# A change to a kernel

A Trainium2 kernel in raw Bass. Each change is traced through the code before it is run; then its result is given, and at the end why.

## The inputs

From the reference program:

~~~python
kernel_name = 'mk_perceiver_d2_seqx_r4_3e1d93'
~~~

The reference program's inputs, by name, type and shape:

~~~text
x: float32 [2, 64, 1024]
ctx_4096: float32 [2, 1024, 1024]
L0_xattn_x1_scale: float32 [1]
L0_xattn_x1_zp: float32 [1]
L0_xattn_x2_scale: float32 [1]
L0_xattn_x2_zp: float32 [1]
L0_attn_W_in: float32 [4096, 1024]
L0_attn_conv_w: float32 [2048, 4]
L0_attn_conv_b: float32 [2048]
L0_attn_Wx: float32 [96, 2048]
L0_attn_dt_ln_w: float32 [64]
L0_attn_b_ln_w: float32 [16]
L0_attn_c_ln_w: float32 [16]
L0_attn_Wdt: float32 [2048, 64]
L0_attn_dt_bias: float32 [2048]
L0_attn_A: float32 [2048, 16]
L0_attn_D_param: float32 [2048]
L0_attn_W_out: float32 [1024, 2048]
L0_ffn_W_base: float32 [1024, 1024]
L0_ffn_b_base: float32 [1024]
L0_ffn_W_router: float32 [8, 1024]
L0_ffn_A: float32 [8, 16, 1024]
L0_ffn_B: float32 [8, 1024, 16]
L1_xattn_Wq: float32 [1024, 1024]
L1_xattn_bq: float32 [1024]
L1_xattn_Wk: float32 [1024, 1024]
L1_xattn_bk: float32 [1024]
L1_attn_Wq: float32 [1024, 1024]
L1_attn_Wk: float32 [1024, 256]
L1_attn_Wv: float32 [1024, 256]
L1_attn_Wo: float32 [1024, 1024]
L1_ffn_up: float32 [16, 64, 256]
L1_ffn_down: float32 [16, 256, 64]
L1_ffn_perm: int32 [1024]
~~~

## The kernel

This version passes the check below. Parts that the changes do not touch are left out, as marked.

~~~python
from contextlib import ExitStack
import concourse.bass as bass
from concourse import mybir
ALU = mybir.AluOpType
ACT = mybir.ActivationFunctionType
AX = mybir.AxisListType.X
F32 = mybir.dt.float32
BF16 = mybir.dt.bfloat16
F32R = mybir.dt.float32r
I32 = mybir.dt.int32
P = 128
B, L = 2, 64
D = 1024
KT = D // P
UK = 4
UN = 512
UNIT = UK * UN
SPARE = 2
SLOTS = 7
LN_EPS = 1e-5
DI = 2048
DT = DI // P
NS = 16
R = 64
CK = 4
NB = 2 * DI // UN
SSM = R + 2 * NS
RMS_EPS = 1e-6
GD = UN // P
NG = DT // GD
HN = NS // 2
STEPS = 2 * DT
SUMS = 6
DIRECT = 2
DVE_TIMES_C = (7, 15, 23)
Z_AT = (2, 6)
DU_AT = (4, 10, 16)
GATE_AT = (8, 13, 19, 22)
GATE_HALF = 2
NE, RANK = 8, 16
LORA_SCALE = 2.0
XSCALE = 1.0 / 32.0
H, HKV, DH = 32, 8, 32
GQ = H // HKV
ASCALE = float(DH) ** -0.5
MH, MD, MM = 16, 64, 256
ROUND = 1.5 * 2.0 ** 23
QMAX = 255.0
QMID = 128.0
# ... lines 50 to 63 left out
def perceiver(nc, dram, out):
# ... lines 65 to 70 left out
    with ExitStack() as stack:
        def sb(name, shape, dtype=F32):
            return stack.enter_context(nc.sbuf_tensor(name, shape, dtype))
        def sem(name):
            return stack.enter_context(nc.semaphore(name))
# ... lines 76 to 78 left out
        hT = sb("hT", [P, KT, P])
        ident = sb("ident", [P, P])
        small = sb("small", [P, 640])
        with nc.sbuf_tensor("arena_halves", [P, 24576], F32R) as arena_r:
            pass
        arena = sb("arena", [P, 24576])
        rounded = sb("rounded", [P, 4 * DI], F32R)
        split = sb("split", [P, 2, KT, P], F32R)
        b_high = sb("b_high", [P, NS], F32R)
        psum = stack.enter_context(nc.psum_tensor("psum", [P, 8, 512], F32))
        def carve(tile, start, *dims):
            size = 1
            for d in dims:
                size *= d
            ap = tile[:, start:start + size]
            if len(dims) == 2:
                ap = ap.rearrange("p (a b) -> p a b", a=dims[0])
            if len(dims) == 3:
                ap = ap.rearrange("p (a b c) -> p a b c", a=dims[0], b=dims[1])
            return ap
# ... lines 99 to 154 left out
        ident2 = carve(arena, 24320, L)
        proj = carve(arena, 16480, 3, UN)
        tanh = carve(arena, 18016, 2, UN)
        wxT = carve(arena, 19040, DT, SSM)
        wdtT = carve(arena, 20576, DI)
        a_par = carve(arena, 22624, DT, NS)
        ssm = carve(arena, 22880, SSM)
        rms_junk = carve(arena, 22976, R)
        dtT = carve(arena, 23040, P)
        half_ones = carve(arena, 23168, P)
        bd_high = rounded[:, 0:NS * L].rearrange("p (n t) -> p n t", n=NS)
        bd_low = rounded[:, DI:DI + NS * L].rearrange("p (n t) -> p n t", n=NS)
        du_high = rounded[:, 2 * DI:3 * DI]
        du_low = rounded[:, 3 * DI:4 * DI]
        sg_high = carve(arena_r, 4192 - UN, DT, P)
        sg_low = carve(arena_r, 6240, DT, P)
        unit_halves = [ap.rearrange("p (a k n) -> p a k n", a=2, k=UK) for ap in (
            rounded[:, 0:2 * UNIT], rounded[:, 2 * UNIT:4 * UNIT], arena_r[:, 11392:11392 + 2 * UNIT])]
        w_ar = carve(arena, 0, KT, NE * RANK + NE)
        lora_b = carve(arena, 1088, D)
        bk = carve(arena, 19040, D)
        b_base = carve(arena, 20576, D)
        bq = carve(arena, 21600, D)
        lora_g = carve(arena, 23296, NE, RANK)
        lora_gT = carve(arena, 23424, P)
        above = carve(arena, 23552, NE, NE)
        ties = carve(arena, 23616, NE, NE)
        ring_more = carve(arena, 7168, UNIT)
        ring_spare = carve(arena, 11392, SPARE, UNIT)
        xq = carve(arena, 0, D)
        xq_split = carve(arena_r, 4096, 2, KT * P).rearrange("p a (k t) -> p a k t", k=KT)
        xk = carve(arena, 2048, D)
        xkT = carve(arena, 3072, KT, P)
        prob = carve(arena, 4096, D)
        probT = carve(arena, 5120, KT, P)
        junk = carve(arena, 1024, D)
        rope_c = carve(arena, 0, D)
        rope_s = carve(arena, 1024, D)
        qrot = carve(arena, 2048, D)
        krot = carve(arena, 3072, HKV * DH)
        krep = carve(arena, 3328, HKV, GQ, DH)
        aqT = carve(arena, 4352, KT, P)
        akT = carve(arena, 5376, KT, P)
# ... lines 198 to 216 left out
        bias_in = sem("bias_in")
# ... lines 218 to 221 left out
        unit_used = sem("unit_used")
# ... lines 223 to 229 left out
        h_ready = sem("h_ready")
# ... lines 231 to 233 left out
        hs_high = sem("hs_high")
        hs_low = sem("hs_low")
        hT_sum = sem("hT_sum")
# ... lines 237 to 273 left out
        du_low_ready = sem("du_low_ready")
# ... lines 275 to 277 left out
        cdiag_ready = sem("cdiag_ready")
        c_psum = sem("c_psum")
        c_ready = sem("c_ready")
        c_rest = sem("c_rest")
        dbu_ready = sem("dbu_ready")
        dA_ready = sem("dA_ready")
        scan_done = sem("scan_done")
        prod_ready = sem("prod_ready")
        dve_prod = sem("dve_prod")
        pairs_ready = sem("pairs_ready")
        reduced = sem("reduced")
        yg_ready = sem("yg_ready")
        sg_high_ready = sem("sg_high_ready")
        sg_low_ready = sem("sg_low_ready")
        y_psum = sem("y_psum")
        ar_psum = sem("ar_psum")
        top_ready = sem("top_ready")
        exp_ready = sem("exp_ready")
        g_ready = sem("g_ready")
        gT_psum = sem("gT_psum")
        gT_ready = sem("gT_ready")
        biased = sem("biased")
        base_psum = sem("base_psum")
        xq_psum = sem("xq_psum")
        xq_ready = sem("xq_ready")
        xqT_psum = sem("xqT_psum")
        xs_high = sem("xs_high")
        xs_low = sem("xs_low")
        xk_psum = sem("xk_psum")
        xk_lo = sem("xk_lo")
        xk_hi = sem("xk_hi")
        xkT_psum = sem("xkT_psum")
        xkT_lo = sem("xkT_lo")
        xkT_hi = sem("xkT_hi")
        score_psum = sem("score_psum")
        sbias_ready = sem("sbias_ready")
        prob_ready = sem("prob_ready")
        probT_psum = sem("probT_psum")
        probT_lo = sem("probT_lo")
        probT_hi = sem("probT_hi")
        xatt_psum = sem("xatt_psum")
        kv_psum = sem("kv_psum")
        aq_psum = sem("aq_psum")
# ... lines 321 to 359 left out
        split_done = []
        def uses(*signals, split=False):
            nonlocal middle
            for signal in signals:
                if signal is None:
                    middle += 1
                    signal = (unit_used, middle)
                if split:
                    split_units.append(len(last_use))
                    split_done.append(signal)
                    signal = (unit_low, len(split_done))
                last_use.append(signal)
# ... lines 372 to 375 left out
        for nh in range(2):
            uses(None, (y_psum, nh + 1), split=True)
        uses(None, None, None, None, split=True)
        uses(None, (xq_psum, 1), None, (xq_psum, 2), split=True)
        uses(None, None, (xk_psum, 1), (xk_psum, 2), split=True)
# ... lines 381 to 385 left out
        uses(None, (kv_psum, 1), split=True)
# ... lines 387 to 399 left out
        def place(n):
            if slot_of[n] > SLOTS:
                return ring_spare[:, slot_of[n] - SLOTS - 1, :]
            return ring_more if slot_of[n] == SLOTS else ring[:, slot_of[n], :]
        def before(n):
            return max(m for m in range(n) if slot_of[m] == slot_of[n])
        def slot(n):
            return place(n).rearrange("p (k n) -> p k n", k=UK)
        def arrived(eng, n):
            if n in spare:
                eng.wait_ge(unit_in[SLOTS + 1], 16 * SPARE)
            else:
                eng.wait_ge(unit_in[slot_of[n]], 16 * slot_of[:n + 1].count(slot_of[n]))
        def code_parts(n):
            return (slice(0, UNIT // 2), slice(UNIT // 2, UNIT)) if n == 7 else (slice(0, UNIT),)
        def proj_bank(j):
            return j % 3 if j <= NG else 4
        def turn_bank(j):
            return 3 + j % 2 if j < NG else 5
        def z_bank(g):
            return 6 + g if g < 2 else 5
        def input_bank(s, b):
            return 2 * (s % 2) + b
        def rows_of(b):
            return slice(L * b, L * b + L)
        def wide(ap, count):
            n = ap.shape[1]
            return ap.rearrange("p (u n) -> p u n", u=1).to_broadcast([P, count, n])
        def along(ap, count):
            n = ap.shape[1]
            return ap.rearrange("p (n u) -> p n u", u=1).to_broadcast([P, n, count])
        block = stack.enter_context(nc.Block())
        @block.sync
        def _(sp):
            sp.dma_start(x[:, :], dram["x"]).then_inc(x_in, 16)
            for n, (name, i) in enumerate(units):
                if n == 12:
                    sp.dma_start(small[:, 320:416], dram["chan"]).then_inc(mamba_in, 16)
                    sp.dma_start(rms_w, dram["rms_w"].to_broadcast([P, SSM])).then_inc(mamba_in, 16)
                    sp.dma_start(wxT, dram["wx"]).then_inc(mamba_in, 16)
                    sp.dma_start(wdtT[0:R + 1, :], dram["wdt"]).then_inc(mamba_in, 16)
                    sp.dma_start(a_par, dram["a_par"]).then_inc(mamba_in, 16)
                if n == more:
                    sp.wait_ge(y_psum, 2)
                elif n in spare:
                    sp.wait_ge(*before_spare)
                elif n >= SLOTS:
                    sp.wait_ge(*last_use[before(n)])
                sp.dma_start(place(n), dram[name][i]).then_inc(unit_in[min(slot_of[n], SLOTS + 1)], 16)
            sp.wait_ge(v_ready, 3)
            sp.dma_start(vdup[L:P, 0, :], vdup[0:L, 0, :]).then_inc(vdup_in, 16)
# ... lines 451 to 457 left out
        def _(pool):
            pool.dma_start(small[:, 160:304], dram["tables"]).then_inc(tables_in, 16)
            pool.memset(ident[:, :], 0.0).then_inc(const_zero, 1)
            pool.memset(minus_half, -0.5).then_inc(const_zero, 1)
# ... lines 462 to 466 left out
            def rstd_of(n):
                pool.wait_ge(var_ready, n + 1)
                pool.tensor_tensor(rstd, var_eps, minus_half[:, 0:1], ALU.pow).then_inc(rstd_ready, 1)
# ... lines 470 to 476 left out
            def q(ins):
                q_steps[0] += 1
                ins.then_inc(q_step, 1)
                pool.wait_ge(q_step, q_steps[0])
# ... lines 481 to 497 left out
            def time_by_u(g):
                pool.wait_ge(delta_ready, g + 1)
                v = slice(GD * g, GD * g + GD)
                pool.tensor_tensor(zbuf[:, g, :].rearrange("p (k t) -> p k t", k=GD), delta[:, v, :], uc[:, v, :],
                                   ALU.mult).then_inc(du_ready, 1)
            def states(s):
                return state[:, s % 3, :].rearrange("p (b q) -> p b q", b=B)
            products = 0
            for s in range(STEPS - DIRECT):
                if s in DVE_TIMES_C:
                    pool.wait_ge(dve_prod, DVE_TIMES_C.index(s) + 1)
                else:
                    pool.wait_ge(scan_done, s + 1)
                    if s < 2:
                        pool.wait_ge(c_rest, 3)
                        pool.wait_ge(c_ready, 1)
                    c = cwide[:, HN * P * (s % 2):HN * P * (s % 2) + HN * P]
                    products += 1
                    pool.tensor_tensor(state[:, s % 3, :], state[:, s % 3, :], c, ALU.mult).then_inc(prod_ready, 1)
                    pool.wait_ge(prod_ready, products)
                v = states(s)
                pool.tensor_tensor(v[:, :, L * 4:L * 6], v[:, :, L * 4:L * 6], v[:, :, L * 6:L * 8],
                                   ALU.add).then_inc(pairs_ready, 1)
                if s == 1:
                    time_by_u(1)
                if s in Z_AT:
                    time_by_u(2 + Z_AT.index(s))
            rstd_of(2)
            for half in range(2):
                pool.wait_ge(hs_low, half + 1)
                v = slice(4 * half, 4 * half + 4)
                pool.tensor_tensor(hT[:, v, :], split[:, 0, v, :].bitcast(F32), split[:, 1, v, :].bitcast(F32),
                                   ALU.add).then_inc(hT_sum, 1)
            pool.wait_ge(bias_in, 48)
            pool.wait_ge(h_ready, 6)
            pool.tensor_tensor(x[:, :], x[:, :], b_base, ALU.add).then_inc(biased, 1)
            rstd_of(3)
            pool.wait_ge(y_psum, 2)
            pool.iota(iota, pattern=[[1, D]], base=0, channel_multiplier=0,
                      allow_small_or_imprecise_dtypes=True).then_inc(iota_ready, 1)
            pool.wait_ge(perm_in, 32)
            pool.wait_ge(tables_in, 16)
            pool.tensor_copy(perm_row, permi).then_inc(perm_f, 1)
            pool.tensor_copy(perm_col, perm_coli).then_inc(perm_f, 1)
            pool.wait_ge(perm_f, 2)
            pool.wait_ge(sbias_ready, 1)
            for k in range(KT):
                if k == 5:
                    rstd_of(4)
                pool.tensor_scalar(onehot[:, k, :], perm_row, row_no[:, k:k + 1], None, ALU.is_equal).then_inc(pick_ready, 1)
            for r in range(GQ):
                pool.wait_ge(hmax_ready, r + 1)
                v = aprob[:, r, :, :]
                pool.tensor_tensor(v, v, along(hmax[:, r, :], L), ALU.subtract).then_inc(as_ready, 1)
            rstd_of(5)
        @block.scalar
        def _(act):
            steps = [0]
            def step(ins):
                steps[0] += 1
                ins.then_inc(act_step, 1)
                act.wait_ge(act_step, steps[0])
            act.dma_start(quant, dram["quant"].to_broadcast([P, 4])).then_inc(quant_in, 16)
            act.dma_start(tri, dram["tri"]).then_inc(tri_in, 16)
            act.wait_ge(const_ready, 3)
            step(act.activation(const_warm, const_warm, ACT.Identity))
            act.wait_ge(scales_ready, 1)
            for n in range(8):
                if n == 2:
                    act.wait_ge(q1_ready, 1)
                    act.activation(codes_junk, h[:, :], ACT.Copy, accum_out=q_sum).then_inc(q_summed, 1)
                arrived(act, n)
                for cols in code_parts(n):
                    v = ring[:, slot_of[n], cols]
                    act.activation(v, v, ACT.Identity, bias=quant[:, 3:4], scale=qrec[:, 1:2]).then_inc(ctx_scaled, 1)
            def left_high(turned, count):
                for half in range(2):
                    act.wait_ge(turned, count + half - 1)
                    v = slice(4 * half, 4 * half + 4)
                    act.activation(split[:, 0, v, :], psum[:, 6 + half, :], ACT.Copy).then_inc(hs_high, 1)
            act.wait_ge(hT_psum, 1)
            act.activation(hT[:, 0:4, :], psum[:, 6, :], ACT.Copy).then_inc(hT_lo, 1)
            def proj_copy(j):
                act.wait_ge(proj_psum, j + 1)
                if j >= 3:
                    act.wait_ge(projT_psum, j - 2)
                act.activation(proj[:, j % 3, :], psum[:, proj_bank(j), :], ACT.Copy).then_inc(proj_sb, 1)
            def half_tanh(n):
                act.wait_ge(conv_half, n + 1)
                if n >= 2:
                    act.wait_ge(gated, n - 1)
                v = uc[:, GD * n:GD * n + GD, :].rearrange("p k t -> p (k t)")
                act.activation(tanh[:, n % 2, :], v, ACT.Tanh).then_inc(tanh_ready, 1)
            def gate_tanh(q):
                act.wait_ge(projT_psum, NG + q + 1)
                act.wait_ge(gated, NG + q - 1)
                act.activation(tanh[:, q % 2, :], psum[:, turn_bank(NG + q), :], ACT.Tanh, scale=0.5).then_inc(tanh_ready, 1)
            def softplus_exp(g):
                act.wait_ge(z_psum, g + 1)
                v = delta[:, GD * g:GD * g + GD, :]
                act.activation(v, psum[:, z_bank(g), :].rearrange("p (k t) -> p k t", k=GD), ACT.Abs).then_inc(z_abs, 1)
                act.wait_ge(z_abs, g + 1)
                act.activation(v, v, ACT.Exp, scale=-1.0).then_inc(z_exp, 1)
            def softplus_log(g):
                act.wait_ge(z_exp, g + 1)
                v = delta[:, GD * g:GD * g + GD, :]
                act.activation(v, v, ACT.Ln, bias=1.0).then_inc(softlog, 1)
            def du_copy(g):
                act.wait_ge(duT_psum, g + 1)
                act.activation(du_high[:, UN * g:UN * g + UN], psum[:, 5, :], ACT.Copy).then_inc(du_high_ready, 1)
            def c_copy(c):
                act.wait_ge(c_psum, 2)
                act.activation(cwide[:, UN * c:UN * c + UN], psum[:, c, :], ACT.Copy).then_inc(c_ready, 1)
            def last_tap(g):
                act.wait_ge(projT_read, g + 1)
                for k in range(GD * g, GD * g + GD):
                    last = act.activation(uc[:, k, :].rearrange("p (b t) -> p b t", b=B), uT[:, k, :, CK - 1:], ACT.Identity,
                                          bias=conv_b[:, k:k + 1], scale=conv_w[:, k, CK - 1:CK])
                last.then_inc(first_tap, 1)
# ... lines 617 to 626 left out
            act.wait_ge(const_ready, 5)
            act.activation(dtT[0:R, :], psum[0:R, 5, 128:256], ACT.Copy).then_inc(dtT_ready, 1)
            act.preload_act_table_set("natural_log_exp_and_others")
            def decay(s, between=None):
# ... lines 631 to 653 left out
            def gated_high(g):
                act.wait_ge(yg_ready, g + 1)
                v = slice(GD * g, GD * g + GD)
                act.activation(sg_high[:, v, :], sg[:, v, :], ACT.Copy).then_inc(sg_high_ready, 1)
            def high(m):
                arrived(act, split_units[m])
                if m >= 3:
                    act.wait_ge(*split_done[m - 3])
                if m % 3 == 2 and split_units[m - 3] < spare[0] < split_units[m]:
                    act.wait_ge(*last_use[spare[-1]])
                act.activation(unit_halves[m % 3][:, 0, :, :], slot(split_units[m]), ACT.Copy).then_inc(unit_high, 1)
            for s in range(3, STEPS):
                decay(s)
                if s - 1 in Z_AT:
                    softplus_exp(2 + Z_AT.index(s - 1))
                    softplus_log(2 + Z_AT.index(s - 1))
                if s - 1 in DU_AT:
                    du_copy(DU_AT.index(s - 1) + 1)
                if s == 9:
                    proj_copy(6)
                if s - 1 in GATE_AT:
                    gate_tanh(GATE_AT.index(s - 1))
                if s == 18:
                    proj_copy(7)
                if s == 30:
                    gated_high(GATE_HALF)
                if s == 26:
                    act.wait_ge(du_low_ready, NG)
                    act.wait_ge(gated, 2 * NG)
                    act.dma_start(lora_b, dram["lora_b"]).then_inc(rank_in, 16)
                    act.dma_start(w_ar, dram["w_ar"]).then_inc(rank_in, 16)
                    act.dma_start(permi, dram["perm_row"].to_broadcast([P, D])).then_inc(perm_in, 16)
                    act.dma_start(perm_coli, dram["perm_col"]).then_inc(perm_in, 16)
                    act.dma_start(b_base, dram["b_base"].to_broadcast([P, D])).then_inc(bias_in, 16)
                    act.dma_start(bq, dram["bq"].to_broadcast([P, D])).then_inc(bias_in, 16)
                    act.dma_start(bk, dram["bk"].to_broadcast([P, D])).then_inc(bias_in, 16)
            act.wait_ge(dbu_ready, STEPS)
            high(0)
            high(1)
            gated_high(3)
            for m in range(2, 7):
                high(m)
            left_high(hT_psum, 4)
            high(7)
            high(8)
            act.wait_ge(top_ready, 1)
            act.activation(gate, logit, ACT.Exp, bias=top).then_inc(exp_ready, 1)
            act.wait_ge(gT_psum, 1)
            act.activation(lora_gT, psum[:, 3, 0:P], ACT.Copy).then_inc(gT_ready, 1)
            high(9)
            high(10)
            left_high(hT_psum, 6)
            high(11)
            high(12)
            def query_high(half):
                act.wait_ge(xqT_psum, half + 1)
                act.activation(xq_split[:, 0, 4 * half:4 * half + 4, :], psum[:, 4 + half, :], ACT.Copy).then_inc(xs_high, 1)
            query_high(0)
            high(13)
            high(14)
            query_high(1)
            high(15)
            act.wait_ge(xk_psum, 1)
            act.activation(xk[:, 0:UN], psum[:, 2, :], ACT.Copy).then_inc(xk_lo, 1)
            act.wait_ge(xkT_psum, 1)
            act.activation(xkT[:, 0:4, :], psum[:, 6, :], ACT.Copy).then_inc(xkT_lo, 1)
            act.wait_ge(sbias_ready, 1)
            for nh in range(2):
                act.activation(prob[:, nh * UN:nh * UN + UN], psum[:, nh, :], ACT.Exp, bias=sbias, scale=XSCALE,
                               accum_out=ssum2[:, nh:nh + 1]).then_inc(prob_ready, 1)
            act.wait_ge(probT_psum, 1)
            act.activation(probT[:, 0:4, :], psum[:, 4, :], ACT.Copy).then_inc(probT_lo, 1)
            high(16)
            left_high(hT_psum, 8)
# ... lines 728 to 735 left out
            for b in range(B):
                rows = slice(L * b, L * b + L)
                to = vdup[rows, b, :].rearrange("p (h d) -> p h d", h=HKV)
                act.activation(to[:, :, 0:DH], psum[rows, 0, 256:512].rearrange("p (h d) -> p h d", h=HKV),
                               ACT.Copy).then_inc(v_ready, 1)
            high(21)
            for n in range(2):
                act.wait_ge(akT_psum, n + 1)
                act.activation(akT[:, 4 * n:4 * n + 4, :], psum[:, 4 + n, :], ACT.Copy).then_inc(akT_ready, 1)
            for n in range(2):
                high(22 + n)
                act.wait_ge(aqT_psum, n + 1)
                act.activation(aqT[:, 4 * n:4 * n + 4, :], psum[:, 6 - 2 * n, :], ACT.Copy).then_inc(aqT_ready, 1)
            for r in range(GQ):
                act.wait_ge(as_ready, r + 1)
                act.activation(aprob[:, r, :, :], aprob[:, r, :, :], ACT.Exp).then_inc(ap_ready, 1)
                if r % 2:
                    act.wait_ge(apT_psum, r)
                    act.activation(aprobT[:, 4 * r - 4:4 * r, :], psum[:, 3 + r, :], ACT.Copy).then_inc(apT_even, 1)
            high(24)
            left_high(attnT_psum, 2)
            high(25)
            left_high(hT_psum, 10)
            act.wait_ge(g_psum, 1)
            act.activation(picked[:, 0:UN], psum[:, 4, :], ACT.Copy).then_inc(picked_lo, 1)
            act.wait_ge(gT_turned, 1)
            act.activation(gT[:, 0:4, :], psum[:, 6, :], ACT.Copy).then_inc(g_lo, 1)
            for q in range(4):
                for r in range(2):
# ... lines 765 to 768 left out
            act.wait_ge(down_psum, 1)
            act.activation(split[:, 0, 0:4, :], psum[:, 0, :], ACT.Copy).then_inc(o_high, 1)
        @block.tensor
        def _(pe):
            def transpose4(bank, tile, first_col, signal):
                for k in range(4):
                    c = first_col + P * k
                    last = pe.transpose(psum[:, bank, P * k:P * k + P], tile[:, c:c + P], ident[:, :])
                last.then_inc(signal, 1)
# ... lines 778 to 782 left out
            for nh in range(2):
# ... lines 784 to 795 left out
                last.then_inc(q_done, 1)
            def split_products(bank, left, m, k0, start, stop, signal, hook=None, fresh=None):
                if fresh:
                    pe.wait_ge(fresh[0], fresh[2])
                pe.wait_ge(unit_low, m + 1)
                unit = unit_halves[m % 3]
                for k in range(UK):
                    for w in range(2):
                        pe.matmul(psum[:, bank, :], left(0, k0 + k), unit[:, w, k, :], start=(start and k == 0 and w == 0),
                                  stop=False)
                if fresh:
                    pe.wait_ge(fresh[1], fresh[2])
                if hook:
                    hook()
                for k in range(UK):
                    last = pe.matmul(psum[:, bank, :], left(1, k0 + k), unit[:, 0, k, :], start=False,
                                     stop=(stop and k == UK - 1))
                last.then_inc(signal, 1)
            def left_half(a, k):
                return split[:, a, k, :]
            def transpose_h(n):
                for half in range(2):
                    pe.wait_ge(h_ready, 2 * n + half + 1)
                    transpose4(6 + half, h, UN * half, hT_psum)
            transpose_h(1)
            def turn(j):
                pe.wait_ge(proj_sb, j + 1)
                if j >= 2 and j < NG:
                    pe.wait_ge(projT_read, j - 1)
                if j == NG:
                    pe.wait_ge(delta_ready, 4)
                if j > NG:
                    pe.wait_ge(du_low_ready, min(j - NG + 2, NG))
                if j == NB - 1:
                    pe.wait_ge(gated, NB - 1)
                transpose4(turn_bank(j), proj[:, j % 3, :], 0, projT_psum)
            w_in = first["w_in"]
            def w_in_product(j, k):
                u = 2 * j + k // UK
                if k == 0 and j >= 3:
                    pe.wait_ge(*((proj_sb, j - 2) if j <= NG else (proj_sb, j) if j > NG + 1 else (projT_read, NG)))
                if k % UK == 0:
                    pe.wait_ge(hT_lo, 1)
                    pe.wait_ge(hT_hi, 1)
                    arrived(pe, w_in + u)
                last = pe.matmul(psum[:, proj_bank(j), :], hT[:, k, :], slot(w_in + u)[:, k % UK, :], start=(k == 0),
                                 stop=(k == KT - 1))
                if k % UK == UK - 1:
                    last.then_inc(proj_psum if k == KT - 1 else unit_used, 1)
            gate_tiles = iter([(j, k) for j in range(NG, NB) for k in range(KT)])
            def gate_products(count):
                for _ in range(count):
                    w_in_product(*next(gate_tiles))
            def small_projection(g):
                if g == 0:
                    pe.wait_ge(mamba_in, 80)
                pe.wait_ge(gated, g + 1)
                for k in range(GD * g, GD * g + GD):
                    last = pe.matmul(psum[:, 5, 0:SSM], uc[:, k, :], wxT[:, k, :], start=(k == 0), stop=(k == DT - 1))
                if g == NG - 1:
                    last.then_inc(ssm_psum, 1)
            def time_steps(g):
                if g == 0:
                    pe.wait_ge(const_ready, 5)
                    pe.wait_ge(dtT_ready, 1)
                if g >= 2:
                    pe.wait_ge(du_low_ready, g - 1)
                for k in range(GD * g, GD * g + GD):
                    last = pe.matmul(psum[:, z_bank(g), P * (k % GD):P * (k % GD) + P], wdtT[0:R + 1, P * k:P * k + P],
                                     dtT[0:R + 1, :], start=True, stop=True)
                last.then_inc(z_psum, 1)
            def turn_dt():
                pe.wait_ge(ssm_normed, 1)
                pe.transpose(psum[0:R, 5, 128:256], ssm[:, 0:R], ident[:, :]).then_inc(dtT_psum, 1)
            def spread_c(half):
                if half == 0:
                    pe.wait_ge(cdiag_ready, 1)
                    pe.wait_ge(proj_sb, NG + 1)
                for b in range(B):
                    last = pe.matmul(psum[:, 2 * half + b, :], half_ones[rows_of(b), :],
                                     cdiag[rows_of(b), HN * half:HN * half + HN, :], start=True, stop=True)
                last.then_inc(c_psum, 1)
            def turn_du(g):
                pe.wait_ge(du_ready, g + 1)
                if g == 0:
                    pe.wait_ge(ssm_sum, 1)
                if g == 1:
                    pe.wait_ge(delta_ready, 3)
                if g >= 2:
                    pe.wait_ge(gated, NG + g - 1)
                transpose4(5, zbuf[:, g, :], 0, duT_psum)
            def scan_input(s):
                if s % (2 * GD) == 0:
                    pe.wait_ge(du_low_ready, s // (2 * GD) + 1)
                if s == 0:
                    pe.wait_ge(bd_high_ready, 1)
# ... lines 892 to 960 left out
            def output(nh, k):
                u = first["w_out"] + nh + 2 * (k // GD)
                if k % GD == 0:
                    arrived(pe, u)
                if k == 0:
                    pe.wait_ge(gated, NB)
                last = pe.matmul(psum[:, 4 + nh, :], sg[:, k, :], slot(u)[:, k % GD, :], start=(k == 0), stop=False)
                if k % GD == GD - 1:
                    last.then_inc(unit_used, 1)
            state_sum(STEPS - 3)
            output(0, 0)
            output(0, 1)
            state_sum(STEPS - 2)
            output(0, 2)
            output(0, 3)
            state_sum(STEPS - 1)
            for k in range(GD):
                output(1, k)
            for nh in range(2):
                for k in range(GD, 2 * GD):
                    output(nh, k)
            for nh in range(2):
                for g in range(GATE_HALF, NG):
                    pe.wait_ge(sg_low_ready, g - GATE_HALF + 1)
                    split_products(4 + nh, lambda a, k: (sg_low if a else sg_high)[:, k, :], 2 * nh + g - GATE_HALF, GD * g,
                                   False, g == NG - 1, y_psum if g == NG - 1 else unit_used)
            transpose_h(2)
            for kh in range(2):
                split_products(0, left_half, 4 + kh, UK * kh, kh == 0, False, unit_used, fresh=(hs_high, hs_low, kh + 1))
            pe.wait_ge(rank_in, 32)
            pe.wait_ge(hT_sum, 2)
            for k in range(KT):
                last = pe.matmul(psum[:, 2, 0:NE * RANK + NE], hT[:, k, :], w_ar[:, k, :], start=(k == 0), stop=(k == KT - 1))
            last.then_inc(ar_psum, 1)
            def experts(nh):
                pe.matmul(psum[:, nh, :], lora_gT, lora_b[:, UN * nh:UN * nh + UN], start=False, stop=True).then_inc(base_psum, 1)
            def first_experts():
                pe.wait_ge(g_ready, 1)
                pe.transpose(psum[:, 3, 0:P], lora_g.rearrange("p e r -> p (e r)"), ident[:, :]).then_inc(gT_psum, 1)
                pe.wait_ge(gT_ready, 1)
                experts(0)
            split_products(1, left_half, 6, 0, True, False, unit_used)
            split_products(1, left_half, 7, UK, False, False, unit_used, hook=first_experts)
            experts(1)
            transpose_h(3)
            def query_half(a, k):
                return xq_split[:, a, k, :]
            split_products(0, left_half, 8, 0, True, False, unit_used, fresh=(hs_high, hs_low, 3))
            split_products(0, left_half, 9, 4, False, True, xq_psum, fresh=(hs_high, hs_low, 4))
            split_products(1, left_half, 10, 0, True, False, unit_used)
            pe.wait_ge(xq_ready, 1)
            transpose4(4, xq, 0, xqT_psum)
            split_products(1, left_half, 11, 4, False, True, xq_psum)
            split_products(2, query_half, 12, 0, True, False, unit_used, fresh=(xs_high, xs_low, 1))
            pe.wait_ge(xq_ready, 2)
            transpose4(5, xq, UN, xqT_psum)
            split_products(3, query_half, 13, 0, True, False, unit_used)
            split_products(2, query_half, 14, 4, False, True, xk_psum, fresh=(xs_high, xs_low, 2))
            split_products(3, query_half, 15, 4, False, True, xk_psum)
            pe.wait_ge(xk_lo, 1)
            transpose4(6, xk, 0, xkT_psum)
            pe.wait_ge(xk_hi, 1)
            transpose4(7, xk, UN, xkT_psum)
            def batched(bank, left, u0, kh, signal):
                arrived(pe, u0)
                arrived(pe, u0 + 1)
                for k in range(UK):
                    for b in range(B):
                        last = pe.matmul(psum[L * b:L * b + L, bank, :], left[:, UK * kh + k, L * b:L * b + L],
                                         slot(u0 + b)[:, k, :], start=(kh == 0 and k == 0), stop=(kh == 1 and k == UK - 1))
                last.then_inc(signal if kh else unit_used, 1)
            pe.wait_ge(xkT_lo, 1)
            for kh in range(2):
# ... lines 1034 to 1060 left out
            def scores(r, half):
                for j in range(4 * half, 4 * half + 4):
                    for b in range(B):
                        rows = slice(DH * r, DH * r + DH)
                        cols = slice(L * b, L * b + L)
                        last = pe.matmul(psum[cols, r, L * j:L * j + L], aqT[rows, j, cols], akT[rows, j, cols],
                                         start=True, stop=True, tile_position=(DH * r, L * b))
                if half:
                    last.then_inc(as_psum, 1)
# ... lines 1070 to 1078 left out
            def turn_prob(r):
                pe.wait_ge(ap_ready, r + 1)
                transpose4(4 + r, flat[:, r, :], 0, apT_psum)
# ... lines 1082 to 1158 left out
        def _(dve):
            steps = [0]
            def step(ins):
                steps[0] += 1
                ins.then_inc(dve_step, 1)
                dve.wait_ge(dve_step, steps[0])
            def halves(nh):
                return slice(UN * nh, UN * nh + UN)
            def statistics(nh):
                dve.bn_stats(stats[:, nh, :], x[:, halves(nh)]).then_inc(stats_ready, 1)
            def norm(n):
                dve.wait_ge(stats_ready, 2 * n + 2)
                step(dve.bn_aggr(mv, stats.rearrange("p a b -> p (a b)")))
                dve.tensor_scalar(var_eps, mv[:, 1:2], LN_EPS, None, ALU.add).then_inc(var_ready, 1)
                dve.wait_ge(rstd_ready, n + 1)
                for nh in range(2):
                    dve.tensor_scalar(h[:, halves(nh)], x[:, halves(nh)], mv[:, 0:1], rstd, ALU.subtract,
                                      ALU.mult).then_inc(h_ready, 1)
            updates = [0]
            def x_updated(ins):
                ins.then_inc(x_ready, 1)
                updates[0] += 1
                dve.wait_ge(x_ready, updates[0])
                statistics((updates[0] - 1) % 2)
            def add_to_x(nh, bank):
                x_updated(dve.tensor_tensor(x[:, halves(nh)], x[:, halves(nh)], psum[:, bank, :], ALU.add))
# ... lines 1185 to 1195 left out
            def code(n):
                for part, cols in enumerate(code_parts(n)):
                    dve.wait_ge(ctx_scaled, n + part + 1)
                    v = ring[:, slot_of[n], cols]
                    step(dve.tensor_scalar(v, v, ROUND, ROUND, ALU.add, ALU.max))
                    dve.tensor_scalar(q2[:, n, cols], v, ROUND + QMAX, ROUND + QMID, ALU.min, ALU.subtract).then_inc(ctx_coded, 1)
# ... lines 1202 to 1206 left out
            def context_offset(nh):
                dve.wait_ge(q_done, nh + 1)
                step(dve.scalar_tensor_tensor(out=x[:, halves(nh)], in0=psum[:, 2 + nh, :], scalar=q_col, in1=x[:, halves(nh)],
                                              op0=ALU.mult, op1=ALU.add))
            def context_product(nh):
                x_updated(dve.scalar_tensor_tensor(out=x[:, halves(nh)], in0=psum[:, nh, :], scalar=q_s12,
                                                   in1=x[:, halves(nh)], op0=ALU.mult, op1=ALU.add))
# ... lines 1214 to 1224 left out
            def left_low(count):
                for half in range(2):
                    v = slice(4 * half, 4 * half + 4)
                    dve.wait_ge(hs_high, count + half - 1)
                    dve.tensor_tensor(split[:, 1, v, :], psum[:, 6 + half, :].rearrange("p (k t) -> p k t", k=4),
                                      split[:, 0, v, :].bitcast(F32), ALU.subtract).then_inc(hs_low, 1)
            dve.wait_ge(hT_psum, 2)
            dve.tensor_copy(hT[:, 4:8, :], psum[:, 7, :]).then_inc(hT_hi, 1)
            dve.wait_ge(mamba_in, 80)
            dve.wait_ge(edge_zero, 2)
            def conv_in(g):
                dve.wait_ge(projT_psum, g + 1)
                dve.tensor_copy(uT[:, GD * g:GD * g + GD, :, CK - 1:],
                                psum[:, turn_bank(g), :].rearrange("p (k b t) -> p k b t", k=GD, b=B)).then_inc(projT_read, 1)
# ... lines 1239 to 1255 left out
            def silu(n):
                dve.wait_ge(tanh_ready, n + 1)
                if n < NG:
                    to = uc[:, GD * n:GD * n + GD, :].rearrange("p k t -> p (k t)")
                    of = to
                else:
                    to = sg[:, GD * (n - NG):GD * (n - NG) + GD, :].rearrange("p k t -> p (k t)")
                    of = psum[:, turn_bank(n), :]
                dve.scalar_tensor_tensor(out=to, in0=tanh[:, n % 2, :], scalar=1.0, in1=of, op0=ALU.add,
                                         op1=ALU.mult).then_inc(gated, 1)
# ... lines 1266 to 1297 left out
            def softplus_out(g):
                dve.wait_ge(softlog, g + 1)
                v = delta[:, GD * g:GD * g + GD, :].rearrange("p k t -> p (k t)")
                dve.scalar_tensor_tensor(out=v, in0=psum[:, z_bank(g), :], scalar=0.0, in1=v, op0=ALU.max,
                                         op1=ALU.add).then_inc(delta_ready, 1)
            def c_rest_copy(c):
                dve.wait_ge(c_psum, c // 2 + 1)
                dve.tensor_copy(cwide[:, UN * c:UN * c + UN], psum[:, c, :]).then_inc(c_rest, 1)
            def du_rest(g):
                dve.wait_ge(du_high_ready, g + 1)
                cols = slice(UN * g, UN * g + UN)
                dve.tensor_tensor(du_low[:, cols], psum[:, 5, :], du_high[:, cols].bitcast(F32),
                                  ALU.subtract).then_inc(du_low_ready, 1)
            softplus_out(0)
            dve.wait_ge(delta_ready, 1)
# ... lines 1313 to 1318 left out
            def scan(s):
                dve.wait_ge(dA_ready, s + 1)
                dve.wait_ge(dbu_ready, s + 1)
                if s >= 3:
                    dve.wait_ge(reduced, s - 2)
                p = input_bank(s, 0)
                dve.tensor_tensor_scan(state[:, s % 3, :], dA[:, s % 3, :], psum[:, p:p + 2, :].rearrange("p a b -> p (a b)"),
                                       0.0, ALU.mult, ALU.add).then_inc(scan_done, 1)
            def times_c(s):
                dve.wait_ge(scan_done, s + 1)
                c = cwide[:, HN * P * (s % 2):HN * P * (s % 2) + HN * P]
                dve.tensor_tensor(state[:, s % 3, :], state[:, s % 3, :], c, ALU.mult).then_inc(dve_prod, 1)
            def gate_y(g):
                dve.wait_ge(reduced, 2 * GD * (g + 1))
                for k in range(GD * g, GD * g + GD):
                    cols = slice(P * (k % GD), P * (k % GD) + P)
                    last = dve.scalar_tensor_tensor(out=uc[:, k, :], in0=uc[:, k, :], scalar=d_par[:, k:k + 1],
                                                    in1=psum[:, 6 + g % 2, cols], op0=ALU.mult, op1=ALU.add)
                step(last)
                v = slice(GD * g, GD * g + GD)
                dve.tensor_tensor(sg[:, v, :], sg[:, v, :], uc[:, v, :], ALU.mult).then_inc(yg_ready, 1)
            def gated_low(g):
                dve.wait_ge(sg_high_ready, g - GATE_HALF + 1)
                v = slice(GD * g, GD * g + GD)
                dve.tensor_tensor(sg_low[:, v, :], sg[:, v, :], sg_high[:, v, :].bitcast(F32), ALU.subtract).then_inc(
                    sg_low_ready, 1)
# ... lines 1345 to 1358 left out
            def low(m):
                dve.wait_ge(unit_high, m + 1)
                unit = unit_halves[m % 3]
                dve.tensor_tensor(unit[:, 1, :, :], slot(split_units[m]), unit[:, 0, :, :].bitcast(F32),
                                  ALU.subtract).then_inc(unit_low, 1)
# ... lines 1364 to 1378 left out
            low(6)
            low(7)
            dve.wait_ge(tri_in, 16)
            dve.wait_ge(ar_psum, 1)
            ranks = NE * RANK
            step(dve.tensor_copy(logit, psum[:, 2, ranks:ranks + NE]))
            step(dve.tensor_reduce(top, logit, AX, ALU.max))
            dve.tensor_scalar(top, top, -1.0, None, ALU.mult).then_inc(top_ready, 1)
            step(dve.tensor_tensor(above, wide(logit, NE), along(logit, NE), ALU.is_gt))
            step(dve.tensor_tensor(ties, wide(logit, NE), along(logit, NE), ALU.is_equal))
            step(dve.tensor_tensor(ties, ties, tri, ALU.mult))
            step(dve.tensor_tensor(above, above, ties, ALU.add))
            step(dve.tensor_reduce(rank, above, AX, ALU.add))
            dve.wait_ge(exp_ready, 1)
            step(dve.scalar_tensor_tensor(out=gate, in0=rank, scalar=1.5, in1=gate, op0=ALU.is_lt, op1=ALU.mult))
            step(dve.tensor_reduce(den, gate, AX, ALU.add))
            step(dve.reciprocal(den_inv, den))
            step(dve.tensor_scalar(gate, gate, den_inv, LORA_SCALE, ALU.mult, ALU.mult))
            dve.tensor_tensor(lora_g, psum[:, 2, 0:ranks].rearrange("p (e r) -> p e r", e=NE), along(gate, RANK),
                              ALU.mult).then_inc(g_ready, 1)
            low(8)
            dve.wait_ge(biased, 1)
            for nh in range(2):
                dve.wait_ge(base_psum, nh + 1)
                add_to_x(nh, nh)
            norm(3)
            left_low(4)
            low(9)
            low(10)
            low(11)
            def query(nh):
                dve.wait_ge(xq_psum, nh + 1)
                dve.tensor_tensor(xq[:, halves(nh)], psum[:, nh, :], bq[:, halves(nh)], ALU.add).then_inc(xq_ready, 1)
            def query_low(half):
                dve.wait_ge(xs_high, half + 1)
                v = slice(4 * half, 4 * half + 4)
                dve.tensor_tensor(xq_split[:, 1, v, :], psum[:, 4 + half, :].rearrange("p (k t) -> p k t", k=4),
                                  xq_split[:, 0, v, :].bitcast(F32), ALU.subtract).then_inc(xs_low, 1)
            query(0)
            low(12)
            query_low(0)
            query(1)
            low(13)
# ... lines 1422 to 1452 left out
            def rotate(source, heads, to, signal):
                v = source.rearrange("p (h d) -> p h d", h=heads)
                c = rope_c[:, 0:heads * DH].rearrange("p (h d) -> p h d", h=heads)
                s = rope_s[:, 0:heads * DH].rearrange("p (h d) -> p h d", h=heads)
                hd = DH // 2
                dve.tensor_tensor(c, v, wide(cosf, heads), ALU.mult)
                dve.tensor_tensor(s[:, :, 0:hd], v[:, :, hd:], wide(sinf[:, 0:hd], heads), ALU.mult)
                step(dve.tensor_tensor(s[:, :, hd:], v[:, :, 0:hd], wide(sinf[:, hd:], heads), ALU.mult))
                dve.tensor_tensor(to.rearrange("p (h d) -> p h d", h=heads), c, s, ALU.add).then_inc(signal, 1)
# ... lines 1462 to 1511 left out
            def split_half(half, bank, high, low):
                v = slice(4 * half, 4 * half + 4)
                if half:
                    dve.tensor_copy(split[:, 0, v, :], psum[:, bank, :]).then_inc(high, 1)
                dve.wait_ge(high, half + 1)
                dve.tensor_tensor(split[:, 1, v, :], psum[:, bank, :].rearrange("p (k t) -> p k t", k=4),
                                  split[:, 0, v, :].bitcast(F32), ALU.subtract).then_inc(low, 1)
            dve.wait_ge(o_high, 1)
            split_half(0, 0, o_high, o_low)
# ... lines 1521 to 1525 left out
def kernel(**inputs):
# ... lines 1527 to 1530 left out
    def blocks(w):
        k, n = w.shape
        w = w.reshape(k // (UK * P), UK, P, n // UN, UN).transpose(3, 0, 2, 1, 4)
        return w.reshape(-1, P, UNIT)
    def tiles(w):
        return w.reshape(w.shape[0] // P, P, -1).transpose(1, 0, 2)
    def both(w0, w1):
        return np.stack([blocks(w0), blocks(w1)], 1).reshape(-1, P, UNIT)
    ctx = f["ctx_4096"]
    half = DH // 2
# ... lines 1541 to 1584 left out
    dram = {name: nc.dram_tensor(f"in_{name}", a.shape, mybir.dt.from_np(a.dtype), kind="ExternalInput").ap()
            for name, a in arrays.items()}
    out = nc.dram_tensor("out", (P, D), F32, kind="ExternalOutput").ap()
# ... lines 1588 to 1591 left out
~~~

## The check

Each version is built for the chip and then run in the instruction-level simulator with its race detector on. The run must end, and the outputs must be finite and agree with the reference within bounds. A version can fail by a data race, a semaphore race, a deadlock, NaN or inf, wrong values, a read of memory that it has not written, or a refusal by the build. The simulator fills memory that was never written with NaN and refuses most reads of bytes that still belong to an earlier tile. The race detector takes semaphore waits and drains, with what follows from them, as order. Queue order serves between TensorE's matmuls and transposes, except in the row-tile case below; on another engine it does not order a compute instruction's write after an earlier compute instruction's read, whatever the distance. It also counts as data races, when nothing orders them, two engines on one PSUM bank and 32-partition quadrant, reads included; two matmuls from different row tiles of one tiling mode into one bank and quadrant; and two Pool instructions in which different Q7 cores both read or both write the same 16 partitions, the cores being counted from each operand's start partition. A wait on an engine's compute instruction covers its earlier compute instructions. Most reads of SBUF or PSUM bytes last written under another tensor's name are refused, padding included.

## Change 1, to the kernel above

~~~diff
--- before.py
+++ after.py
@@ -173,7 +173,8 @@
         w_ar = carve(arena, 0, KT, NE * RANK + NE)
         lora_b = carve(arena, 1088, D)
         bk = carve(arena, 19040, D)
-        b_base = carve(arena, 20576, D)
+        b_base = arena[0:1, 20576:20576 + D]
+        ones_row = arena[0:1, 2112:2112 + P]
         bq = carve(arena, 21600, D)
         lora_g = carve(arena, 23296, NE, RANK)
         lora_gT = carve(arena, 23424, P)
@@ -296,7 +297,7 @@
         g_ready = sem("g_ready")
         gT_psum = sem("gT_psum")
         gT_ready = sem("gT_ready")
-        biased = sem("biased")
+        ones_set = sem("ones_set")
         base_psum = sem("base_psum")
         xq_psum = sem("xq_psum")
         xq_ready = sem("xq_ready")
@@ -522,15 +523,9 @@
                     time_by_u(1)
                 if s in Z_AT:
                     time_by_u(2 + Z_AT.index(s))
+            pool.wait_ge(du_low_ready, NG)
+            pool.memset(ones_row, 1.0).then_inc(ones_set, 1)
             rstd_of(2)
-            for half in range(2):
-                pool.wait_ge(hs_low, half + 1)
-                v = slice(4 * half, 4 * half + 4)
-                pool.tensor_tensor(hT[:, v, :], split[:, 0, v, :].bitcast(F32), split[:, 1, v, :].bitcast(F32),
-                                   ALU.add).then_inc(hT_sum, 1)
-            pool.wait_ge(bias_in, 48)
-            pool.wait_ge(h_ready, 6)
-            pool.tensor_tensor(x[:, :], x[:, :], b_base, ALU.add).then_inc(biased, 1)
             rstd_of(3)
             pool.wait_ge(y_psum, 2)
             pool.iota(iota, pattern=[[1, D]], base=0, channel_multiplier=0,
@@ -684,7 +679,7 @@
                     act.dma_start(w_ar, dram["w_ar"]).then_inc(rank_in, 16)
                     act.dma_start(permi, dram["perm_row"].to_broadcast([P, D])).then_inc(perm_in, 16)
                     act.dma_start(perm_coli, dram["perm_col"]).then_inc(perm_in, 16)
-                    act.dma_start(b_base, dram["b_base"].to_broadcast([P, D])).then_inc(bias_in, 16)
+                    act.dma_start(b_base, dram["b_base"]).then_inc(bias_in, 16)
                     act.dma_start(bq, dram["bq"].to_broadcast([P, D])).then_inc(bias_in, 16)
                     act.dma_start(bk, dram["bk"].to_broadcast([P, D])).then_inc(bias_in, 16)
             act.wait_ge(dbu_ready, STEPS)
@@ -694,6 +689,9 @@
             for m in range(2, 7):
                 high(m)
             left_high(hT_psum, 4)
+            for half in range(2):
+                act.wait_ge(hs_low, half + 1)
+                act.activation(hT[:, 4 * half:4 * half + 4, :], psum[:, 6 + half, :], ACT.Copy).then_inc(hT_sum, 1)
             high(7)
             high(8)
             act.wait_ge(top_ready, 1)
@@ -984,9 +982,13 @@
                     pe.wait_ge(sg_low_ready, g - GATE_HALF + 1)
                     split_products(4 + nh, lambda a, k: (sg_low if a else sg_high)[:, k, :], 2 * nh + g - GATE_HALF, GD * g,
                                    False, g == NG - 1, y_psum if g == NG - 1 else unit_used)
+            pe.wait_ge(bias_in, 48)
+            pe.wait_ge(ones_set, 1)
+            for nh in range(2):
+                pe.matmul(psum[:, nh, :], ones_row, b_base[:, UN * nh:UN * nh + UN], start=True, stop=False)
             transpose_h(2)
             for kh in range(2):
-                split_products(0, left_half, 4 + kh, UK * kh, kh == 0, False, unit_used, fresh=(hs_high, hs_low, kh + 1))
+                split_products(0, left_half, 4 + kh, UK * kh, False, False, unit_used, fresh=(hs_high, hs_low, kh + 1))
             pe.wait_ge(rank_in, 32)
             pe.wait_ge(hT_sum, 2)
             for k in range(KT):
@@ -999,7 +1001,7 @@
                 pe.transpose(psum[:, 3, 0:P], lora_g.rearrange("p e r -> p (e r)"), ident[:, :]).then_inc(gT_psum, 1)
                 pe.wait_ge(gT_ready, 1)
                 experts(0)
-            split_products(1, left_half, 6, 0, True, False, unit_used)
+            split_products(1, left_half, 6, 0, False, False, unit_used)
             split_products(1, left_half, 7, UK, False, False, unit_used, hook=first_experts)
             experts(1)
             transpose_h(3)
@@ -1397,7 +1399,6 @@
             dve.tensor_tensor(lora_g, psum[:, 2, 0:ranks].rearrange("p (e r) -> p e r", e=NE), along(gate, RANK),
                               ALU.mult).then_inc(g_ready, 1)
             low(8)
-            dve.wait_ge(biased, 1)
             for nh in range(2):
                 dve.wait_ge(base_psum, nh + 1)
                 add_to_x(nh, nh)
~~~

### Trace

1. The diff, hunk by hunk.
   - `b_base` becomes `arena[0:1, 20576:21600]`, and `ones_row = arena[0:1, 2112:2240]` is new.
   - Semaphore `biased` is replaced by `ones_set`.
   - Pool loses the two `hT` sums and the `x + b_base` add. It gains `wait_ge(du_low_ready, NG)` and a memset of `ones_row`.
   - The `b_base` DMA loads one row.
   - ACT gains two copies from banks 6 and 7 into `hT`, each raising `hT_sum`.
   - PE gains waits on `bias_in` 48 and `ones_set` 1, then two K=1 matmuls with `start=True` into banks 0 and 1.
   - The first split products on banks 0 and 1 (units 4 and 6) lose their start.
   - DVE loses `wait_ge(biased, 1)`.

2. New operands. The stationary operand is [1,128] and the moving operand is [1,512], both fp32 from partition 0; the output is [128,512], which is exactly one 2 KiB bank. PE reads SBUF and writes PSUM, so each is legal. The old `dram["b_base"].to_broadcast([P, D])` implies a one-row source, which matches [1,1024]. The value computed is 1.0 · b_base on all 128 rows, the bias that Pool used to add. Both operands start in row group 0, as do those of the products added after them in the bank, so no second row tile enters the accumulation group.

3. Accumulation in banks 0 and 1. For nh=0 and nh=1 the matmul has `start=True, stop=False`. Then `split_products(0, …, 4 + kh, …, False, …)` adds for kh=0 and 1, and `experts(0)` ends the group with stop. Bank 1 gets units 6 and 7, then `experts(1)`. Could a start in between clear bits? Between them PE writes bank 2 (`w_ar`), bank 3 (`gT`) and banks 6 and 7 (transposes). The Trainium skill's PSUM page confines a first-matmul clear to the one bank of the output, so the bits of banks 0 and 1 survive.

4. Earlier readers of banks 0 and 1. `input_bank(s, b)` gives banks 0 and 1 for even s; the last is s=30, read by `scan(30)` on DVE. PE has waited for `sg_low_ready` 1 and 2 before the new matmuls. Those are raised by DVE after `gate_y(2)` and `gate_y(3)`, the latter needing `reduced` 32, so all scans are behind them. The bank reads by `c_copy` and `c_rest_copy` precede the scans by their data. Later readers are `add_to_x(nh, nh)`, after `base_psum`. No overlap is found.

5. Who writes `b_base` and `ones_row` before PE reads? Three DMAs raise `bias_in` by 16 each, to 48; PE waits for all of it, so partial arrival cannot pass. The memset raises `ones_set` to 1, and PE waits for 1. The DMAs are issued by ACT at s=26, and Pool reaches the memset after s=29; neither needs the new matmul, so no cycle appears.

6. Does `ones_row` overwrite something alive? `w_ar` takes 0..1088 and `lora_b` 1088..2112, so both end where it begins. `xk` (2048..3072) covers it, but is written by ACT after `xk_psum`, far behind the matmul. Earlier buffers are in omitted carve lines. `uT` holds 16·2·67 = 2144 floats, if it starts at 0, and the constants 4192 and 6240 suggest 2048-float neighbours at 2144, 4192 and 6240. The first 96 floats of a neighbour would then be hit on partition 0. `sg_low` at 6240 would fit over `sg` in place, and `sg_high` at 4192-UN would fit over spent `delta` tiles, leaving `uc` or `zbuf` at 2144. For `zbuf`, `du_low_ready` NG closes it. For `uc` tile 0, the last use is `gate_y(0)`; whether `scan_done` 30 covers it lies in omitted DVE lines. If `sg` stood there it would clash with `output(0, 0)`. The printed lines do not settle this, so it stays a residual risk.

7. ACT copies into `hT`. `left_high(hT_psum, 4)` waits for 3 and 4, then raises `hs_high` to 1 and 2. DVE `left_low` reads bank 6, raising `hs_low` to 1, then bank 7, raising it to 2. ACT reads bank 6 only after `hs_low` 1, and bank 7 only after `hs_low` 2, so ACT and DVE never share a bank unordered. PE rewrites banks 6 and 7 in `transpose_h(3)`, after its own `wait_ge(hT_sum, 2)`. The `hT` readers in `w_in_product` are older PE instructions covered by `hT_psum` 4.

8. Could ACT now stall? It waits for `hs_low` 2 before `high(7)`. DVE's `low(7)` needs `unit_high` 8, but the matching `left_low` is not printed before `low(6)`; it falls in the gap just above. The printed `left_low(4)` waits for `hs_high` 3 and 4, so an earlier one must supply 1 and 2. PE needs `hs_low` 1 for unit 4 and `hs_low` 2 for unit 5; ACT has already done `high(6)`. With `left_low` before `low(6)`, everything it needs is already issued.

9. Waits removed with `biased`. It carried `h_ready` 6 and `bias_in` 48 to DVE. Now `base_psum` 1 carries both: PE waited for `bias_in` 48, and `transpose_h(2)` waited for `h_ready` 5 and 6. So the write of `x` follows norm 2's reads, and `query` finds `bq` landed. No other engine writes `x` here. `rstd_of(3)` still waits for `var_ready` 4, and the `iota` after it keeps its order.

10. Values. `hT` now holds the PSUM transpose itself instead of high plus low, no worse for the routing. The bias enters `x` once for each half, through `add_to_x`.

11. Forecast: a pass is the likelier result. The riskiest new access is the `ones_row` memset at 2112..2240; `pool.wait_ge(du_low_ready, NG)`, behind the last scan product, orders it after the likely former owners. The remaining doubt is a race there with a live mamba buffer.

Verdict before the run: it passes the check (chance of passing: 73 in 100).

### Result

The version passed the check.

## Why change 1 passed

A near version failed with a data race:

~~~text
PsumBankConflict: PSUM bank conflict (core 0): DVE READ(psum) and the earlier Activation READ(psum) both use PSUM bank 6, partitions 0-31, and nothing orders them: the earlier instruction is Activation instruction #335 and engine DVE is only synchronized with Activation instructions through #333.
Prior Instruction I-880 : ACT Activation out=[dt.float32@hT_set:[[1024, 128], [1, 512]]] in=[dt.float32@psum_set+3072:[[4096, 128], [1, 512]], 0, 1, 0] func=ActivationFunctionType.Copy  update:S[hT_sum]++1
[cut]
~~~

From that version to this one:

~~~diff
--- before.py
+++ after.py
@@ -691,4 +691,5 @@
             left_high(hT_psum, 4)
             for half in range(2):
+                act.wait_ge(hs_low, half + 1)
                 act.activation(hT[:, 4 * half:4 * half + 4, :], psum[:, 6 + half, :], ACT.Copy).then_inc(hT_sum, 1)
             high(7)
~~~

The easiest place to break is the pair of ACT copies into `hT`. The passing kernel's Pool sum read only SBUF, `split[:, 0, v, :]` and `split[:, 1, v, :]`. The ACT copies instead read `psum[:, 6 + half, :]`, the banks that DVE's `left_low` also reads to form the low halves.

`left_low` starts half 0 once `hs_high` is 1, right after ACT's first bank 6 read. ACT goes on to bank 7 and then to bank 6 again. Here `act.wait_ge(hs_low, half + 1)` holds that second read until DVE has finished with the bank: bank 6 behind `hs_low` 1, bank 7 behind `hs_low` 2.

The near version differs by this line alone. Its message names the ACT copy from `psum_set+3072` that raises `hT_sum`, Activation #335, against a DVE read of bank 6, with DVE synchronized only through #333. The pair is likely `left_low`'s half 0, since one wait on `hs_high` gives exactly that much order.

The rule is in the message and the check: two engines may not use one bank and quadrant unordered, reads included. The Trainium skill's PSUM page reports the same for ScalarE and VectorE reads on silicon. PE rewrites both banks only after `pe.wait_ge(hT_sum, 2)`. The kernel on a chip: not run.

The trace in hindsight. Step 7 decided it: it found the shared banks and closed each with the `hs_low` wait that the near version lacks. Two statements in it are false, though neither changes the verdict. Step 6 says `w_ar` and `lora_b` both end where `ones_row` begins: `w_ar` ends at 1088, and only `lora_b` ends at 2112. Step 4 says the C copies precede the scans by their data: `cwide` feeds the products that follow the scans, where Pool waits for `c_rest` 3 and `c_ready` 1. Recounted: `left_high(hT_psum, 4)` waits for 3 and 4, and `left_low` raises `hs_low` to 1 and 2.

Step 6 guessed at the layout around 2112..2240; `uT` and its neighbours are not printed. Step 8 assumed a `left_low` in the left-out DVE lines before `low(6)`. The pass settles in the simulator that the `ones_row` memset meets no race or live data the check could see, and that ACT does not stall. Its closing step ranked the memset as riskiest, while the near version's run points to the bank read.

To carry over. When a sum over SBUF halves is replaced by another engine's copy straight from PSUM, look for every other engine still reading that bank and check that a semaphore orders the two reads, since read against read also counts as a conflict.
